# A change to a kernel

A Trainium2 kernel in raw Bass. Each change is traced through the code before it is run; then its result is given, and at the end why.

## The inputs

The reference program's inputs, by name, type and shape:

~~~text
x: float32 [8, 256, 144]
cond_1152: float32 [8, 144]
L0_cond_w_mod: float32 [144, 864]
L0_cond_b_mod: float32 [864]
L0_cond_w_qkv: float32 [144, 432]
L0_cond_b_qkv: float32 [432]
L0_cond_g_q: float32 [9]
L0_cond_g_k: float32 [9]
L0_cond_w_proj: float32 [144, 144]
L0_cond_b_proj: float32 [144]
L0_cond_w1: float32 [144, 576]
L0_cond_b1: float32 [576]
L0_cond_w2: float32 [576, 144]
L0_cond_b2: float32 [144]
~~~

## The kernel

This version passes the check below. Parts that the changes do not touch are left out, as marked.

~~~python
from contextlib import ExitStack
import concourse.bass as bass
from concourse import mybir
F32 = mybir.dt.float32
F16 = mybir.dt.float16
I32 = mybir.dt.int32
ACT = mybir.ActivationFunctionType
ALU = mybir.AluOpType
AX = mybir.AxisListType
ds = bass.ds
B, N, H = 8, 256, 144
NH, HD = 16, 9
MLP = 4 * H
P = 128
I = N // P
QKV = 3 * H
EPS = 1e-6
JG = 4
SLOT = 32
NC = 4
CW = H // NC
KR = 3 * CW + 2
HT = H // 2
FT = 120
NF = 5
FW = [FT, FT, FT, FT, MLP - 4 * FT]
U = 8
XS, WS = 2.0 ** 4, 2.0 ** 8
QS = 2.0 ** 12
# ... lines 30 to 37 stand in the diff
    def after(self, b, name):
        return b * len(self.names) + (self.names.index(name) + 1)
class Prep:
    def __init__(self, sem, tag):
        self.pool = Steps(sem(tag + "_pool"), "z0 z1 za xm")
        self.gain = Steps(sem(tag + "_gain"), "sh qg")
        self.dve = Steps(sem(tag + "_dve"), "ssum n1 n2 rstd kn qn khi klo qhi qlo kT qT")
        self.x = Steps(sem(tag + "_x"), "xhi xlo xT")
        self.act = Steps(sem(tag + "_act"), "sq raw ln y0")
        self.pe = Steps(sem(tag + "_pe"), "kT qT")
        self.qkv = Steps(sem(tag + "_qkv"), "qkv")
        self.xpe = Steps(sem(tag + "_xpe"), "xT")
class Stats:
    def __init__(self, sem, tag, tiles):
        self.tiles = tiles
        self.of = slice(tiles.start, tiles.stop)
        self.bn = sem(tag + "_bn")
        self.act = Steps(sem(tag + "_ln"), "ln y0")
        self.root = Steps(sem(tag + "_root"), "n1 n2 rstd")
def build(nc, x, cT, w_mod, b_mod, w_qkv, g_q, g_k, w_proj, b_proj, w1, w2, b2, ident, lo_rows, out):
    with ExitStack() as ctx:
        def sb(name, shape, dt=F32):
            return ctx.enter_context(nc.sbuf_tensor(name, shape, dt))
        def sem(name):
            return ctx.enter_context(nc.semaphore(name))
        id32 = sb("id32", [P, P])
        id16 = sb("id16", [P, P], F16)
        lo_row = sb("lo_row", [KR, 1])
        eps = sb("eps", [P, 1])
        c_sb = sb("c_sb", [HT, 2, B])
# ... lines 68 to 74 stand in the diff
        mbc = sb("mbc", [P, B, MODS * H])
        gqk = sb("gqk", [P, 2, HD])
# ... lines 77 to 86 left out
        wq_m = sb("wq_m", [KR, NC, 2 * NH])
        wq_h = sb("wq_h", [KR, NC, QKV], F16)
# ... lines 89 to 95 stand in the diff
        ly = sb("ly", [P, B * I])
        y0 = sb("y0", [P, B * I])
        nt = sb("nt", [P, B * I])
        rstd = sb("rstd", [P, B * I])
# ... lines 100 to 103 left out
        xT = sb("xT", [KR, NC, N], F16)
# ... lines 105 to 117 left out
        kT = [sb(f"kT{i}", [P, JG, N], F16) for i in range(2)]
# ... lines 119 to 123 left out
        pTs = sb("pTs", [P, NP, 4 * N])
        pT = [pTs[:, i, :].rearrange("p (g n) -> p g n", g=4) for i in range(NP)]
        wm_sb = pTs[0:HT].rearrange("p i n -> p (i n)")[:, 0:12 * H].rearrange("p (h n) -> p h n", h=2)
# ... lines 127 to 139 stand in the diff
        nt2 = sb("nt2", [P, B * I])
        minus_half = sb("minus_half", [P, T])
# ... lines 142 to 148 left out
        hT, zT, yo = [], [], []
# ... lines 150 to 158 left out
        w1_f = late[0:KR, at // 2:at // 2 + NC * MLP].rearrange("p (c n) -> p c n", c=NC)
        w1_h = late[0:KR, at - NC * MLP // 2:at].bitcast(F16).rearrange("p (c n) -> p c n", c=NC)
        ps_s = ctx.enter_context(nc.psum_tensor("ps_s", [P, 4, 512], F32))
        ps_o = ctx.enter_context(nc.psum_tensor("ps_o", [P, 2, 512], F32))
# ... lines 163 to 169 stand in the diff
        zeroed = sem("zeroed")
        ones_set = sem("ones_set")
# ... lines 172 to 178 stand in the diff
        set_act = Steps(sem("set_act"), "c_e")
        set_pe = sem("set_pe")
        pre = Prep(sem, "pre")
        gen_pe = sem("gen_pe")
        gen_max = sem("gen_max")
# ... lines 184 to 198 stand in the diff
        ln2_T = Steps(sem("ln2_T"), "zT0 zT1")
        stat2 = sem("stat2")
        root_dve = Steps(sem("root_dve"), "n1 n2 rstd")
# ... lines 202 to 208 stand in the diff
        fin_dve = Steps(sem("fin_dve"), "yg0 yo0 yg1 yo1")
        stored = [sem(f"stored{i}") for i in range(2)]
# ... lines 211 to 216 stand in the diff
            return S is prep and (not isinstance(b, int) or b > 0)
        def two_before(b):
            return not isinstance(b, int) or b > 1
        def needs_max(eng):
            eng.wait_ge(set_dve.sem, set_dve.after(0, "flag"))
            return eng.value_load(flag[0:1, 0:1], min_val=0, max_val=1)
        @block.sync
        def _(sp):
            sp.dma_start(c_sb[:], cT).then_inc(ld_c, 16)
            sp.dma_start(wm_sb, w_mod).then_inc(ld_wm, 16)
            sp.dma_start(id32[:], ident).then_inc(ld_id, 16)
            sp.dma_start(xall[:], x.rearrange("b (p i) c -> p b (i c)", i=I)).then_inc(ld_x, 16)
# ... lines 229 to 241 stand in the diff
                             yo[k % 2]).then_inc(stored[k % 2], 16)
            for n in range(2):
                sp.wait_ge(fin_dve.sem, fin_dve.after(NB - 1, f"yo{n}"))
                sp.dma_start(out[B - 2 + n].rearrange("(p i) c -> p (i c)", i=I),
                             yo[(NB - 1) % 2][:, n, :]).then_inc(stored[(NB - 1) % 2], 16)
            sp.wait_ge(stored[0], 16 * (NB // 2))
            sp.wait_ge(stored[1], 16 * (NB // 2 + 1))
        @block.gpsimd
        def _(pool):
# ... lines 251 to 259 left out
            for i in range(2):
                nc.gpsimd.memset(v[i][:, :, :, HD:HD + 1], 1.0 / UNSCALE).then_inc(ones_set, 1)
# ... lines 262 to 267 stand in the diff
                nc.gpsimd.tensor_tensor(z[:], z[:], rstd[:, ds(b * I, I)].unsqueeze(2).broadcast_to([P, I, H]),
                                        ALU.mult).then_inc(S.pool.sem, 1)
            def modulate(b, S):
# ... lines 271 to 275 left out
                nc.gpsimd.tensor_tensor(xa[:], z[:], mb(b, A1), ALU.mult).then_inc(S.pool.sem, 1)
                pool.wait_ge(S.pool.sem, S.pool.after(b, "za"))
# ... lines 278 to 285 stand in the diff
                nc.gpsimd.tensor_copy(qst[:, :, 3 * HD:3 * HD + 3],
                                      shift[:, ds(b, 1), :].rearrange("p o (t s) -> p (o t) s", s=3)
# ... lines 288 to 291 left out
                nc.gpsimd.tensor_tensor(qg[:], qn[:], gbc[:].rearrange("p (o h) d -> p o (h d)", o=1)
                                        .broadcast_to([P, I, H]), ALU.mult).then_inc(S.gain.sem, 1)
            def v_slots(b, par):
                pool.wait_ge(prep.act.sem, prep.act.after(b, "raw"))
                if two_before(b):
                    pool.wait_ge(summed, (b - 1) * U)
                nc.gpsimd.tensor_copy(v[par][:, :, :, 0:HD],
                                      raw[:, :, 2 * H:3 * H].rearrange("p i (h d) -> p i h d", d=HD)).then_inc(v_in, 1)
            with pool.If(needs_max(pool) == 1):
                pool.wait_ge(first_stats.root.sem, first_stats.root.after(0, "rstd"))
                pool.wait_ge(gen_stats.root.sem, gen_stats.root.after(0, "rstd"))
# ... lines 303 to 310 left out
            pool.wait_ge(first_stats.root.sem, first_stats.root.after(0, "rstd"))
# ... lines 312 to 314 left out
            modulate(1, prep)
# ... lines 316 to 344 stand in the diff
            iteration(B - 3, 1, norms=False)
# ... lines 346 to 352 stand in the diff
                return mbc[:, 2 * k:2 * k + 2, r * H:(r + 1) * H].unsqueeze(2).broadcast_to([P, 2, I, H])
            def modulate2(k):
# ... lines 355 to 357 left out
                nc.gpsimd.tensor_tensor(by_batch(z2a), by_batch(z2), m2(k, A2), ALU.mult).then_inc(ln2_mod.sem, 1)
                pool.wait_ge(ln2_mod.sem, ln2_mod.after(k, "za"))
# ... lines 360 to 372 stand in the diff
            nc.gpsimd.tensor_tensor(y2[:, EARLY:], ly2[:, EARLY:], minus_half[:], ALU.pow).then_inc(root_pool, 1)
            modulate2(3)
        @block.scalar
        def _(act):
            act.dma_start(gqk[:, 0, :], g_q.rearrange("(o c) -> o c", o=1).broadcast_to([P, HD])).then_inc(ld_g, 16)
            act.dma_start(gqk[:, 1, :], g_k.rearrange("(o c) -> o c", o=1).broadcast_to([P, HD])).then_inc(ld_g, 16)
            act.preload_act_table_set("natural_log_exp_and_others")
# ... lines 380 to 387 stand in the diff
                nc.scalar.activation(ly[:, S.of], mv[:, S.of, 1], ACT.Ln, bias=eps[:, 0:1]).then_inc(S.act.sem, 1)
# ... lines 389 to 391 left out
            def squares(b, S):
# ... lines 393 to 395 left out
                nc.scalar.activation(sq[:], ps_x[:, :, 0:2 * H], ACT.Square, scale=UNSCALE / 3.0).then_inc(S.act.sem, 1)
            def raw_out(b, S):
# ... lines 398 to 400 left out
                nc.scalar.activation(raw[:], ps_x[:, :, 0:QKV], ACT.Copy).then_inc(S.act.sem, 1)
# ... lines 402 to 406 left out
                    act.wait_ge(S.dve.sem, S.dve.after(b - 1, "rstd"))
# ... lines 408 to 420 left out
            def exponentials(n, u):
                act.wait_ge(scored, n * U + u + 1)
                if is_later(n) or u >= NP:
                    act.wait_ge(summed, n * U + (u - NP + 1))
                nc.scalar.activation(pT[u % NP].rearrange("p g n -> p (g n)"),
                                     ps_s[:, 2 * (u % 2):2 * (u % 2) + 2, :].rearrange("p a n -> p (a n)"),
# ... lines 427 to 433 stand in the diff
                act.wait_ge(root_act.sem, root_act.after(0, "ln"))
                nc.scalar.activation(y2[:, 0:EARLY], ly2[:, 0:EARLY], ACT.Exp, scale=-0.5).then_inc(root_act.sem, 1)
            def iteration(n, par, first=False, makes=True, ahead=True):
                exponentials(n, 0)
                if makes:
                    squares(n + 1, prep)
                    raw_out(n + 1, prep)
                if not first:
                    output(n - 1, 3, 1 - par)
# ... lines 443 to 453 stand in the diff
                exponentials(n, 6)
# ... lines 455 to 461 stand in the diff
            iteration(B - 2, 0, ahead=False)
            iteration(B - 1, 1, makes=False, ahead=False)
            act.preload_act_table_set("gelu_apprx_tanh_and_others")
            output(B - 1, 3, 1)
            for k in range(NB):
                for f in range(NF):
                    act.wait_ge(hid_pe, NF * k + f + 1)
                    if k >= 2:
                        act.wait_ge(y_pe, 2 * (k - 1))
                    nc.scalar.activation(hT[k % 2][0:FW[f], f, :], ps_s[0:FW[f], (NF * k + f) % 4, :],
                                         ACT.Gelu_apprx_tanh, scale=UNSCALE).then_inc(gelued, 1)
        @block.vector
        def _(dve):
            D = set_dve
# ... lines 476 to 481 stand in the diff
            nc.vector.reciprocal(c_s[:], c_e[:]).then_inc(D.sem, 1)
            done("c2")
            nc.vector.tensor_tensor(c_s[:], c_s[:], c_sb[:], ALU.mult).then_inc(D.sem, 1)
            dve.wait_ge(ld_g, 32)
            nc.vector.tensor_tensor(gp[:], gqk[:, 0, :], gqk[:, 1, :], ALU.mult).then_inc(D.sem, 1)
            done("gp")
            nc.vector.tensor_scalar(gneg[:], gp[:], -1.0, None, ALU.mult).then_inc(D.sem, 1)
            done("gneg")
            nc.vector.tensor_tensor(gabs[:], gp[:], gneg[:], ALU.max).then_inc(D.sem, 1)
            done("gabs")
            nc.vector.tensor_reduce(gmax[:], gabs[:], AX.X, ALU.max).then_inc(D.sem, 1)
            done("gmax")
            nc.vector.tensor_scalar(gsafe[:], gmax[:], 1e-30, None, ALU.max).then_inc(D.sem, 1)
            done("gsafe")
            nc.vector.reciprocal(ginv[:], gsafe[:]).then_inc(D.sem, 1)
# ... lines 497 to 499 left out
            nc.vector.tensor_scalar(escale[:], gsafe[:], 1.0 / (3.0 * QS * QS), None, ALU.mult).then_inc(D.sem, 1)
            nc.vector.tensor_scalar(flagf[:], gmax[:], SAFE_BOUND / 3.0, None, ALU.is_gt).then_inc(D.sem, 1)
            done("flagf")
            nc.vector.tensor_copy(flag[:], flagf[:]).then_inc(D.sem, 1)
            xi = xall[:].rearrange("p b (i c) -> p (b i) c", i=I)
            def x_stats(S):
                for t in S.tiles:
                    nc.vector.bn_stats(bst[:, t, :], xi[:, t, :]).then_inc(S.bn, 1)
            def x_aggregate(S):
                dve.wait_ge(S.bn, len(S.tiles))
                for t in S.tiles:
                    nc.vector.bn_aggr(mv[:, t, :], bst[:, t, :]).then_inc(S.bn, 1)
            def x_newton(S):
                dve.wait_ge(S.act.sem, S.act.after(0, "y0"))
                newton(nc, dve, S.root, 0, nt[:, S.of], y0[:, S.of], mv[:, S.of, 1], rstd[:, S.of])
            dve.wait_ge(ld_x, 16)
            x_stats(first_stats)
# ... lines 517 to 523 stand in the diff
            m3 = mod[:].rearrange("b (a k h) -> b a k h", a=2, k=3)
# ... lines 525 to 531 stand in the diff
            nc.vector.tensor_reduce(wq_m[:], wh, AX.X, ALU.add).then_inc(D.sem, 1)
            x_newton(first_stats)
            done("mean")
            nc.vector.scalar_tensor_tensor(wh, wq_m[:].unsqueeze(3).broadcast_to([KR, NC, 2 * NH, HD]), -1.0 / HD, wh,
                                           ALU.mult, ALU.add).then_inc(D.sem, 1)
            done("centred")
            nc.vector.tensor_scalar(wq_h[:], wq_f, WS, lo_row[:, 0:1], ALU.mult, ALU.mult).then_inc(D.sem, 1)
            done("wq_h")
            nc.vector.scalar_tensor_tensor(wq[:], wq_f, WS, wq_h[:], ALU.mult, ALU.subtract).then_inc(D.sem, 1)
            def stack(b, S):
                dve.wait_ge(S.pool.sem, S.pool.after(b, "xm"))
                if is_later(b, S):
                    dve.wait_ge(S.xpe.sem, S.xpe.after(b - 1, "xT"))
                xc = xm[:].rearrange("p i (c w) -> p (i c) w", w=CW)
                slots = xst[:, :, 0:3 * CW].rearrange("p t (s w) -> p t s w", w=CW)
                if not is_later(b, S):
                    dve.wait_ge(ones_set, 6)
                nc.vector.tensor_copy(slots[:, :, 0:3:2, :], xc.unsqueeze(2).broadcast_to([P, I * NC, 2, CW])
# ... lines 550 to 556 stand in the diff
                nc.vector.tensor_copy(xT[:], bank[0:KR]).then_inc(S.x.sem, 1)
            def sums(b, S):
                dve.wait_ge(S.act.sem, S.act.after(b, "sq"))
                nc.vector.tensor_reduce(ssum[:], sq[:].rearrange("p i (h d) -> p (i h) d", d=HD), AX.X, ALU.add
                                        ).then_inc(S.dve.sem, 1)
            def norm_qk(b, S):
                dve.wait_ge(S.act.sem, S.act.after(b, "y0"))
                newton(nc, dve, S.dve, b, qnt[:], qy0[:], ssum[:], qrs[:])
                dve.wait_ge(S.dve.sem, S.dve.after(b, "rstd"))
# ... lines 566 to 575 left out
                    dve.wait_ge(S.pe.sem, S.pe.after(b - 1, "kT"))
# ... lines 577 to 583 left out
            def split_q(b, S):
                dve.wait_ge(S.gain.sem, S.gain.after(b, "qg"))
                qh = qg[:].rearrange("p i (h d) -> p (i h) d", d=HD)
                slots = qst[:, :, 0:3 * HD].rearrange("p t (s d) -> p t s d", d=HD)
                nc.vector.tensor_copy(slots[:, :, 0:3:2, :], qh.unsqueeze(2).broadcast_to([P, I * NH, 2, HD])
                                      ).then_inc(S.dve.sem, 1)
                dve.wait_ge(S.dve.sem, S.dve.after(b, "qhi"))
                nc.vector.tensor_tensor(slots[:, :, 1, :], qh, slots[:, :, 0, :], ALU.subtract).then_inc(S.dve.sem, 1)
            def k_out(b, S, par):
                dve.wait_ge(S.pe.sem, S.pe.after(b, "kT"))
# ... lines 594 to 616 left out
            with dve.If(needs_max(dve) == 1):
# ... lines 618 to 620 left out
                dve.wait_ge(gen_stats.root.sem, gen_stats.root.after(0, "rstd"))
# ... lines 622 to 632 left out
            stack(0, prep)
            xT_out(0, prep)
# ... lines 635 to 641 stand in the diff
            split_q(0, prep)
# ... lines 643 to 645 left out
            def normalise(n):
                dve.wait_ge(post_pe.sem, post_pe.after(n, "otok"))
                ot = ps_x[:].rearrange("p i (h s) -> p (i h) s", s=SLOT)
                nc.vector.reciprocal(rden[:], ot[:, :, HD]).then_inc(post_dve.sem, 1)
                dve.wait_ge(post_dve.sem, post_dve.after(n, "rden"))
                nc.vector.tensor_tensor(o_tok[:], ot[:, :, 0:HD], rden[:].unsqueeze(2).broadcast_to([P, I * NH, HD]),
# ... lines 652 to 697 stand in the diff
            iteration(B - 2, 0, ahead=False)
            def standardise2(k):
                if k:
                    dve.wait_ge(ln2_mod.sem, ln2_mod.after(k - 1, "za"))
                xk = xall[:, 2 * k:2 * k + 2, :].rearrange("p b (i c) -> p (b i) c", i=I)
                for t in range(T):
                    nc.vector.tensor_scalar(z2[:, t, :], xk[:, t, :], mv2[:, T * k + t, 0:1],
                                            rstd2[:, T * k + t:T * k + t + 1],
                                            ALU.subtract, ALU.mult).then_inc(ln2_z.sem, 1)
            def stack2(k):
# ... lines 708 to 715 left out
                nc.vector.tensor_tensor(slots[:, :, 1, :], zc, slots[:, :, 0, :], ALU.subtract).then_inc(ln2_parts.sem, 1)
            def zT_out(k):
                for h in range(2):
                    dve.wait_ge(ln2_pe.sem, ln2_pe.after(k, f"zT{h}"))
                    if k >= 2:
# ... lines 721 to 727 stand in the diff
                dve.wait_ge(stat2, tiles.stop)
                r = slice(tiles.start, tiles.stop)
# ... lines 730 to 736 stand in the diff
                        dve.wait_ge(fin_dve.sem, fin_dve.after(k - 1, f"yo{n}"))
                    b = 2 * k + n
                    nc.vector.tensor_tensor(yg[:, n, :].rearrange("p (i c) -> p i c", i=I),
                                            ps_o[:, n, 0:I * H].rearrange("p (i c) -> p i c", i=I), mb(b, GM),
                                            ALU.mult).then_inc(fin_dve.sem, 1)
                    dve.wait_ge(fin_dve.sem, fin_dve.after(k, f"yg{n}"))
                    if k >= 2:
                        dve.wait_ge(stored[k % 2], 16 * (k // 2))
# ... lines 745 to 755 stand in the diff
            nc.vector.scalar_tensor_tensor(w1s[:], w1_f, WS, w1_h, ALU.mult, ALU.subtract).then_inc(w1_made, 1)
            projected(B - 2)
# ... lines 758 to 773 stand in the diff
            dve.wait_ge(root_pool, 2)
# ... lines 775 to 781 stand in the diff
            zT_out(3)
# ... lines 783 to 785 left out
        def _(pe):
            pe.wait_ge(ld_wm, 16)
            pe.wait_ge(set_dve.sem, set_dve.after(0, "c_s"))
            for a in range(2):
                for h in range(2):
                    mm = nc.tensor.matmul(ps_s[0:B, a, 0:3 * H], c_s[:, h, :], wm_sb[:, h, a * 3 * H:(a + 1) * 3 * H],
# ... lines 792 to 798 stand in the diff
                        tr = nc.tensor.transpose(bank[0:KR, c, i * P:(i + 1) * P], xst[:, i * NC + c, 0:KR], id16[:])
                tr.then_inc(S.xpe.sem, 1)
            def make_qkv(b, S):
                pe.wait_ge(S.x.sem, S.x.after(b, "xT"))
                for i in range(I):
                    for c in range(NC):
                        mm = nc.tensor.matmul(ps_x[:, i, 0:QKV], xT[:, c, i * P:(i + 1) * P], wq[:, c, :],
                                              start=(c == 0), stop=(c == NC - 1))
                mm.then_inc(S.qkv.sem, 1)
# ... lines 808 to 825 left out
            with pe.If(needs_max(pe) == 1):
                with pe.Fori(0, B) as b:
# ... lines 828 to 834 left out
                    for m in range(I * NH // 2):
# ... lines 836 to 838 left out
                        for g in range(2):
                            j, rows = 2 * (m % 8 // 4) + g, row_group(m % 4)
                            mm = nc.tensor.matmul(ps_x[:, m % 2, g * N:(g + 1) * N], qT[0][rows, j, i * P:(i + 1) * P],
                                                  kT[0][rows, j, :], start=True, stop=True)
                        mm.then_inc(gen_pe, 1)
# ... lines 844 to 850 stand in the diff
            def scores(n, u, par):
                hp, i = divmod(u, 2)
                if u == 0:
                    pe.wait_ge(prep.dve.sem, prep.dve.after(n, "qT"))
                if is_later(n) or u >= 2:
                    pe.wait_ge(exped, n * U + (u - 1))
                for half in range(2):
                    for a in range(2):
                        j, rows = 2 * (hp // 2) + half, row_group(2 * (hp % 2) + a)
                        mm = nc.tensor.matmul(ps_s[:, 2 * (u % 2) + a, half * N:(half + 1) * N],
                                              kT[par][rows, j, i * P:(i + 1) * P], qT[par][rows, j, :],
                                              start=True, stop=True)
                mm.then_inc(scored, 1)
            def values(n, u, par):
                j, i = divmod(u, 2)
                if u == 0:
                    pe.wait_ge(v_in, n + 1)
                pe.wait_ge(exped, n * U + (u + 1))
                if i == 0 and (is_later(n) or j >= 2):
# ... lines 870 to 876 stand in the diff
                pe.wait_ge(o_out, (n + 1) * JG)
                ot = ps_x[:].rearrange("p i (jp g0 rp g1 s) -> p i jp rp g1 g0 s", jp=2, g0=2, rp=2, g1=2)
                for i in range(I):
                    for j in range(JG):
                        tr = nc.tensor.transpose(ot[:, i, j // 2, j % 2], oT[par][:, j, i * P:(i + 1) * P], id32[:])
                tr.then_inc(post_pe.sem, 1)
            def transpose_o_tok(n):
                pe.wait_ge(post_dve.sem, post_dve.after(n, "o"))
                ov = o_tok[:].rearrange("p (i h) d -> p i (h d)", i=I)
                for c in range(2):
                    for i in range(I):
                        tr = nc.tensor.transpose(ps_x[0:HT, 0, c * N + i * P:c * N + (i + 1) * P],
                                                 ov[:, i, c * HT:(c + 1) * HT], id32[:])
                tr.then_inc(post_pe.sem, 1)
            def project(n):
# ... lines 892 to 952 stand in the diff
            iteration(B - 2, 0, ahead=False)
# ... lines 954 to 963 left out
            def hidden(k, tiles):
                pe.wait_ge(ln2_T.sem, ln2_T.after(k, "zT1"))
                for f in tiles:
# ... lines 967 to 969 left out
                    for c in range(NC):
                        mm = nc.tensor.matmul(ps_s[0:FW[f], m % 4, :], w1s[:, c, f * FT:f * FT + FW[f]], zT[k % 2][:, c, :],
                                              start=(c == 0), stop=(c == NC - 1))
# ... lines 973 to 991 stand in the diff
            values(n, 1, par)
            scores(n, 3, par)
            values(n, 2, par)
# ... lines 995 to 1004 left out
            pe.wait_ge(gated, B - 1)
# ... lines 1006 to 1008 left out
            pe.wait_ge(exped, B * U)
            hidden(0, range(0, 2))
            transpose_o(n, par)
            hidden(0, range(2, 4))
            transpose_o_tok(n)
            hidden(0, range(4, NF))
            project(n)
            pe.wait_ge(o_out, B * JG)
            mlp_out(0, range(0, 1))
            pe.wait_ge(gated, B)
            transpose_z(1)
            mlp_out(0, range(1, 2))
            for k in range(1, NB):
                hidden(k, range(NF))
# ... lines 1023 to 1025 left out
def newton(nc, dve, steps, b, t, y, var, result):
    nc.vector.scalar_tensor_tensor(t, y, HALF_STEP, y, ALU.mult, ALU.mult).then_inc(steps.sem, 1)
    dve.wait_ge(steps.sem, steps.after(b, "n1"))
    nc.vector.scalar_tensor_tensor(t, var, EPS, t, ALU.add, ALU.mult).then_inc(steps.sem, 1)
    dve.wait_ge(steps.sem, steps.after(b, "n2"))
    nc.vector.scalar_tensor_tensor(result, t, 1.5, y, ALU.add, ALU.mult).then_inc(steps.sem, 1)
# ... lines 1032 to 1075 left out
~~~

## The check

Each version is built for the chip and then run in the instruction-level simulator with its race detector on. The run must end, and the outputs must be finite and agree with the reference within bounds. A version can fail by a data race, a semaphore race, a deadlock, NaN or inf, wrong values, a read of memory that it has not written, or a refusal by the build. The simulator fills memory that was never written with NaN and refuses most reads of bytes that still belong to an earlier tile.

## Change 1, to the kernel above

~~~diff
--- before.py
+++ after.py
@@ -30,8 +30,8 @@
 UNSCALE = 1.0 / (XS * WS)
 SAFE_BOUND = 60.0
 HALF_STEP = -0.5
-MODS = 8
-A1, A2, B1, B2, GA, GM, GAB, GMB = range(MODS)
+MODS = 6
+A1, A2, B1, B2, GA, GM = range(MODS)
 class Steps:
     def __init__(self, sem, names):
         self.sem, self.names = sem, names.split()
@@ -68,7 +68,6 @@
         c_e = sb("c_e", [HT, 2, B])
         c_s = sb("c_s", [HT, 2, B])
         bm_sb = sb("bm_sb", [B, 6 * H])
-        bias2 = sb("bias2", [B, 2, H])
         mod = sb("mod", [B, 6 * H])
         mrow = sb("mrow", [B, MODS, H])
         mod_rows = nc.dram_tensor("mod_rows", [B, MODS * H], F32).ap()
@@ -89,7 +88,7 @@
         wq = sb("wq", [KR, NC, QKV], F16)
         w1s = sb("w1s", [KR, NC, MLP], F16)
         w2_sb = sb("w2_sb", [FT, NF, H])
-        wp_sb = sb("wp_sb", [HT, 2, H])
+        wp_sb = sb("wp_sb", [HT + 1, 2, H])
         xall = sb("xall", [P, B, I * H])
         bst = sb("bst", [P, B * I, 6])
         mv = sb("mv", [P, B * I, 2])
@@ -127,13 +126,11 @@
         oT = [sb(f"oT{i}", [P, JG, N]) for i in range(2)]
         rden = sb("rden", [P, I * NH])
         o_tok = sb("o_tok", [P, I * NH, HD])
-        o_ch = sb("o_ch", [HT, 2, N])
+        o_ch = sb("o_ch", [HT + 1, 2, N])
         xt = sb("xt", [P, I, H])
         NB = B // 2
         T = 2 * I
         EARLY = (NB - 1) * T
-        bst2 = sb("bst2", [P, I, 6])
-        x1 = sb("x1", [P, I, H])
         mv2 = sb("mv2", [P, B * I, 2])
         ly2 = sb("ly2", [P, B * I])
         y2 = sb("y2", [P, B * I])
@@ -163,7 +160,7 @@
         ps_x = ctx.enter_context(nc.psum_tensor("ps_x", [P, 2, 512], F32))
         def bank16(i, c=4):
             return ps_x[:, i, :].bitcast(F16).rearrange("p (c n) -> p c n", c=c)
-        first_o = ps_o[:, 0, :].bitcast(F16).rearrange("p (c n) -> p c n", c=NC)
+        x_bank = ps_o[:, 0, :].bitcast(F16).rearrange("p (c n) -> p c n", c=NC)
         ld_c, ld_wm, ld_x, ld_wq, ld_id, ld_g, ld_w, ld_w1, ld_b = (
             sem(s) for s in "ld_c ld_wm ld_x ld_wq ld_id ld_g ld_w ld_w1 ld_b".split())
         rows_out = sem("rows_out")
@@ -172,7 +169,7 @@
         mod_bc = [sem(f"mod_bc{b}") for b in range(B)]
         w1_made = sem("w1_made")
         set_dve = Steps(sem("set_dve"), "eps c1 c2 c_s gp gneg gabs gmax gsafe ginv gbc escale flagf flag "
-                        "id16 mod mA mB mG mGB mean centred wq_h wq")
+                        "id16 mod mA mB mG mean centred wq_h wq")
         first_stats = Stats(sem, "first_stats", range(2 * I))
         rest_stats = Stats(sem, "rest_stats", range(2 * I, B * I))
         gen_stats = Stats(sem, "gen_stats", range(2 * I, B * I))
@@ -184,15 +181,16 @@
         gen_dve = Steps(sem("gen_dve"), "s0 hi r1 mid r2 lo")
         prep = Prep(sem, "prep")
         v_in = sem("v_in")
-        biased = sem("biased")
         scored = sem("scored")
         exped = sem("exped")
         summed = sem("summed")
         o_out = sem("o_out")
         post_pe = Steps(sem("post_pe"), "otok och proj")
-        post_dve = Steps(sem("post_dve"), "rden o och x1 bn0 bn1 bs")
+        post_dve = Steps(sem("post_dve"), "rden o och x1 bn0 bn1")
         gated = sem("gated")
-        kept = sem("kept")
+        b2_row = sem("b2_row")
+        o_ones = sem("o_ones")
+        h_ones = sem("h_ones")
         ln2_z = Steps(sem("ln2_z"), "z0 z1 z2 z3")
         ln2_mod = Steps(sem("ln2_mod"), "za zm")
         ln2_parts = Steps(sem("ln2_parts"), "zhi zlo")
@@ -202,7 +200,6 @@
         root_act = Steps(sem("root_act"), "ln y0")
         root_pool = sem("root_pool")
         ln2_pe = Steps(sem("ln2_pe"), "zT0 zT1")
-        res_pool = sem("res_pool")
         hid_pe = sem("hid_pe")
         gelued = sem("gelued")
         y_pe = sem("y_pe")
@@ -211,6 +208,8 @@
         block = ctx.enter_context(nc.Block())
         def xb(b):
             return xall[:, ds(b, 1), :].rearrange("p o (i c) -> p (o i) c", i=I)
+        def proj_bank(n):
+            return ps_o[:, 0, :] if n < B - 2 else ps_x[:, 1, :]
         def mb(b, k):
             return mbc[:, ds(b, 1), k * H:(k + 1) * H].broadcast_to([P, I, H])
         def is_later(b, S=prep):
@@ -229,13 +228,16 @@
             sp.dma_start(wq_f, w_qkv).then_inc(ld_wq, 16)
             sp.dma_start(lo_row[:], lo_rows).then_inc(ld_wq, 16)
             sp.dma_start(w2_sb[:], w2).then_inc(ld_w, 16)
-            sp.dma_start(wp_sb[:], w_proj).then_inc(ld_w, 16)
-            sp.wait_ge(set_dve.sem, set_dve.after(0, "mGB"))
+            sp.dma_start(wp_sb[0:HT], w_proj).then_inc(ld_w, 16)
+            sp.dma_start(wp_sb[HT:HT + 1, 0, :], b_proj.rearrange("(o c) -> o c", o=1)).then_inc(ld_w, 16)
+            sp.wait_ge(set_dve.sem, set_dve.after(0, "mG"))
             sp.dma_start(mod_rows, mrow[:].rearrange("b m h -> b (m h)")).then_inc(rows_out, 16)
             sp.wait_ge(rows_out, 16)
             for b in range(B):
                 sp.dma_start(mbc[:, b, :], mod_rows[b:b + 1, :].broadcast_to([P, MODS * H])).then_inc(mod_bc[b], 16)
             sp.dma_start(w1_f, w1).then_inc(ld_w1, 16)
+            sp.wait_ge(ld_w, 48)
+            sp.dma_start(w2_sb[FW[-1]:FW[-1] + 1, NF - 1, :], b2.rearrange("(o c) -> o c", o=1)).then_inc(b2_row, 16)
             for k in range(NB - 1):
                 sp.wait_ge(fin_dve.sem, fin_dve.after(k, "yo1"))
                 sp.dma_start(out[2 * k:2 * k + 2].rearrange("b (p i) c -> p b (i c)", i=I),
@@ -262,6 +264,12 @@
             def standardise(b, S):
                 if is_later(b, S):
                     pool.wait_ge(S.pool.sem, S.pool.after(b - 1, "za"))
+                if S is prep:
+                    for i in range(I):
+                        t = b * I + i
+                        nc.gpsimd.tensor_scalar(z[:, i, :], xall[:, b, i * H:(i + 1) * H], mv[:, t, 0:1], rstd[:, t:t + 1],
+                                                ALU.subtract, ALU.mult).then_inc(S.pool.sem, 1)
+                    return
                 nc.gpsimd.tensor_tensor(z[:], xb(b), mv[:, ds(b * I, I), 0:1].broadcast_to([P, I, H]),
                                         ALU.subtract).then_inc(S.pool.sem, 1)
                 pool.wait_ge(S.pool.sem, S.pool.after(b, "z0"))
@@ -278,8 +286,6 @@
                 if is_later(b, S):
                     pool.wait_ge(S.x.sem, S.x.after(b - 1, "xlo"))
                 nc.gpsimd.tensor_tensor(xm[:], xa[:], mb(b, B1), ALU.add).then_inc(S.pool.sem, 1)
-            def bias_in(b):
-                nc.gpsimd.tensor_tensor(xb(b), xb(b), mb(b, GAB), ALU.add).then_inc(biased, 1)
             def gains(b, S):
                 if is_later(b, S):
                     pool.wait_ge(S.pe.sem, S.pe.after(b - 1, "qT"))
@@ -316,29 +322,20 @@
             pool.wait_ge(ones_set, 6)
             v_slots(0, 0)
             gains(0, prep)
-            bias_in(0)
-            bias_in(1)
             pool.wait_ge(rest_stats.root.sem, rest_stats.root.after(0, "rstd"))
             standardise(2, prep)
             modulate(2, prep)
-            bias_in(2)
-            def keep(n):
-                pool.wait_ge(post_dve.sem, post_dve.after(n, "x1"))
-                nc.gpsimd.tensor_copy(xb(n), x1[:]).then_inc(kept, 1)
-            def iteration(n, par, keeps=True, norms=True):
+            def iteration(n, par, norms=True):
                 v_slots(n + 1, 1 - par)
                 gains(n + 1, prep)
                 if norms:
                     standardise(n + 3, prep)
                     modulate(n + 3, prep)
-                    bias_in(n + 3)
-                if keeps:
-                    keep(n - 2)
-            iteration(0, 0, keeps=False)
+            iteration(0, 0)
             for b in range(4, B):
                 pool.wait_ge(mod_bc[b], 16)
-            iteration(1, 1, keeps=False)
-            with pool.Fori(1, 2) as it:
+            iteration(1, 1)
+            for it in range(1, 2):
                 iteration(it * 2, 0)
                 iteration(it * 2 + 1, 1)
             iteration(B - 4, 0)
@@ -346,7 +343,6 @@
             iteration(B - 2, 0, norms=False)
             pool.wait_ge(ld_w1, 16)
             nc.gpsimd.tensor_scalar(w1_h, w1_f, WS, lo_row[:, 0:1], ALU.mult, ALU.mult).then_inc(w1_made, 1)
-            keep(B - 3)
             def by_batch(t):
                 return t.rearrange("p (b i) c -> p b i c", i=I)
             def m2(k, r):
@@ -360,13 +356,9 @@
                 if k:
                     pool.wait_ge(ln2_parts.sem, ln2_parts.after(k - 1, "zlo"))
                 nc.gpsimd.tensor_tensor(by_batch(z2m), by_batch(z2a), m2(k, B2), ALU.add).then_inc(ln2_mod.sem, 1)
-                xk = xall[:, 2 * k:2 * k + 2, :].rearrange("p b (i c) -> p b i c", i=I)
-                nc.gpsimd.tensor_tensor(xk, xk, m2(k, GMB), ALU.add).then_inc(res_pool, 1)
             modulate2(0)
-            keep(B - 2)
             modulate2(1)
             modulate2(2)
-            keep(B - 1)
             pool.wait_ge(stat2, B * I)
             nc.gpsimd.tensor_scalar(ly2[:, EARLY:], mv2[:, EARLY:, 1], EPS, None, ALU.add).then_inc(root_pool, 1)
             pool.wait_ge(root_pool, 1)
@@ -380,8 +372,6 @@
             act.wait_ge(ld_c, 16)
             nc.scalar.activation(c_e[:], c_sb[:], ACT.Exp, scale=-1.0).then_inc(set_act.sem, 1)
             act.dma_start(bm_sb[:], b_mod.rearrange("(o c) -> o c", o=1).broadcast_to([B, 6 * H])).then_inc(ld_b, 16)
-            act.dma_start(bias2[:, 0, :], b_proj.rearrange("(o c) -> o c", o=1).broadcast_to([B, H])).then_inc(ld_b, 16)
-            act.dma_start(bias2[:, 1, :], b2.rearrange("(o c) -> o c", o=1).broadcast_to([B, H])).then_inc(ld_b, 16)
             act.wait_ge(set_dve.sem, set_dve.after(0, "eps"))
             def x_roots(S):
                 act.wait_ge(S.bn, 2 * len(S.tiles))
@@ -427,7 +417,7 @@
                                      ACT.Exp, scale=escale[:, 0:1]).then_inc(exped, 1)
             def output(n, j, par):
                 act.wait_ge(summed, n * U + (2 * j + 2))
-                nc.scalar.activation(oT[par][:, j, :], ps_o[:, j % 2, 0:N], ACT.Copy).then_inc(o_out, 1)
+                nc.scalar.activation(oT[par][:, j, :], ps_o[:, 1, (j % 2) * N:(j % 2 + 1) * N], ACT.Copy).then_inc(o_out, 1)
             def early_roots():
                 act.wait_ge(stat2, EARLY)
                 nc.scalar.activation(ly2[:, 0:EARLY], mv2[:, 0:EARLY, 1], ACT.Ln, bias=eps[:, 0:1]).then_inc(root_act.sem, 1)
@@ -443,11 +433,11 @@
                 if makes:
                     roots(n + 1, prep)
                 exponentials(n, 1)
-                if not makes:
-                    early_roots()
                 exponentials(n, 2)
                 output(n, 0, par)
                 exponentials(n, 3)
+                if not makes:
+                    early_roots()
                 exponentials(n, 4)
                 output(n, 1, par)
                 exponentials(n, 5)
@@ -455,7 +445,7 @@
                 output(n, 2, par)
                 exponentials(n, 7)
             iteration(0, 0, first=True)
-            with act.Fori(0, (B - 4) // 2) as it:
+            for it in range((B - 4) // 2):
                 iteration(it * 2 + 1, 1)
                 iteration(it * 2 + 2, 0)
             iteration(B - 3, 1)
@@ -476,6 +466,8 @@
             def done(name):
                 dve.wait_ge(D.sem, D.after(0, name))
             nc.vector.memset(eps[:], EPS).then_inc(D.sem, 1)
+            nc.vector.memset(o_ch[64:HT + 1], 1.0).then_inc(o_ones, 1)
+            nc.vector.memset(hT[0][FW[-1]:FW[-1] + 1, NF - 1, :], 1.0).then_inc(h_ones, 1)
             dve.wait_ge(set_act.sem, set_act.after(0, "c_e"))
             nc.vector.tensor_scalar(c_e[:], c_e[:], 1.0, None, ALU.add).then_inc(D.sem, 1)
             done("c1")
@@ -517,7 +509,7 @@
             dve.wait_ge(ld_id, 16)
             nc.vector.tensor_copy(id16[:], id32[:]).then_inc(D.sem, 1)
             dve.wait_ge(set_pe, 1)
-            dve.wait_ge(ld_b, 48)
+            dve.wait_ge(ld_b, 16)
             nc.vector.tensor_tensor(mod[:].rearrange("b (a n) -> b a n", a=2), ps_s[0:B, 0:2, 0:3 * H],
                                     bm_sb[:].rearrange("b (a n) -> b a n", a=2), ALU.add).then_inc(D.sem, 1)
             done("mod")
@@ -525,7 +517,6 @@
             nc.vector.tensor_scalar(mrow[:, A1:A1 + 2, :], m3[:, :, 1, :], 1.0, XS, ALU.add, ALU.mult).then_inc(D.sem, 1)
             nc.vector.tensor_scalar(mrow[:, B1:B1 + 2, :], m3[:, :, 0, :], XS, None, ALU.mult).then_inc(D.sem, 1)
             nc.vector.tensor_copy(mrow[:, GA:GA + 2, :], m3[:, :, 2, :]).then_inc(D.sem, 1)
-            nc.vector.tensor_tensor(mrow[:, GAB:GAB + 2, :], m3[:, :, 2, :], bias2[:], ALU.mult).then_inc(D.sem, 1)
             x_aggregate(first_stats)
             dve.wait_ge(ld_wq, 32)
             wh = wq_f[:, :, 0:2 * H].rearrange("p c (h d) -> p c h d", d=HD)
@@ -550,7 +541,7 @@
                                       ).then_inc(S.x.sem, 1)
                 dve.wait_ge(S.x.sem, S.x.after(b, "xhi"))
                 nc.vector.tensor_tensor(slots[:, :, 1, :], xc, slots[:, :, 0, :], ALU.subtract).then_inc(S.x.sem, 1)
-            def xT_out(b, S, bank=bank16(1)):
+            def xT_out(b, S, bank=x_bank):
                 dve.wait_ge(S.xpe.sem, S.xpe.after(b, "xT"))
                 if is_later(b, S):
                     dve.wait_ge(S.qkv.sem, S.qkv.after(b - 1, "qkv"))
@@ -635,7 +626,7 @@
             x_stats(rest_stats)
             stack(1, prep)
             sums(0, prep)
-            xT_out(1, prep, first_o)
+            xT_out(1, prep)
             x_aggregate(rest_stats)
             norm_qk(0, prep)
             split_k(0, prep)
@@ -652,46 +643,45 @@
                                         ALU.mult).then_inc(post_dve.sem, 1)
             def channels(n):
                 dve.wait_ge(post_pe.sem, post_pe.after(n, "och"))
-                nc.vector.tensor_copy(o_ch[:], ps_x[0:HT, 0, :].rearrange("p (c n) -> p c n", c=2)).then_inc(post_dve.sem, 1)
+                nc.vector.tensor_copy(o_ch[0:HT], ps_x[0:HT, 0, :].rearrange("p (c n) -> p c n", c=2)).then_inc(post_dve.sem, 1)
             def projected(n):
                 dve.wait_ge(post_pe.sem, post_pe.after(n, "proj"))
-                nc.vector.tensor_tensor(xt[:], ps_x[:, 1, 0:I * H].rearrange("p (i c) -> p i c", i=I), mb(n, GA),
+                nc.vector.tensor_tensor(xt[:], proj_bank(n)[:, 0:I * H].rearrange("p (i c) -> p i c", i=I), mb(n, GA),
                                         ALU.mult).then_inc(gated, 1)
             def residual(n):
                 dve.wait_ge(gated, n + 1)
-                dve.wait_ge(biased, n + 1)
-                dve.wait_ge(kept, n)
-                nc.vector.tensor_tensor(x1[:], xb(n), xt[:], ALU.add).then_inc(post_dve.sem, 1)
+                nc.vector.tensor_tensor(xb(n), xb(n), xt[:], ALU.add).then_inc(post_dve.sem, 1)
                 dve.wait_ge(post_dve.sem, post_dve.after(n, "x1"))
                 for i in range(I):
-                    nc.vector.bn_stats(bst2[:, i, :], x1[:, i, :]).then_inc(post_dve.sem, 1)
-                dve.wait_ge(post_dve.sem, post_dve.after(n, "bn1"))
-                nc.vector.tensor_copy(bst[:, ds(n * I, I), :], bst2[:]).then_inc(post_dve.sem, 1)
+                    nc.vector.bn_stats(bst[:, n * I + i, :], xall[:, n, i * H:(i + 1) * H]).then_inc(post_dve.sem, 1)
             def iteration(n, par, first=False, makes=True, ahead=True):
+                if ahead and not first:
+                    stack(n + 2, prep)
                 if makes:
                     sums(n + 1, prep)
-                if ahead:
+                if ahead and first:
                     stack(n + 2, prep)
+                if n >= 2:
+                    projected(n - 2)
                 if makes:
                     norm_qk(n + 1, prep)
                 if not first:
                     normalise(n - 1)
                 if makes:
                     split_k(n + 1, prep)
-                if makes:
-                    split_q(n + 1, prep)
-                if ahead:
-                    xT_out(n + 2, prep)
                 if not first:
                     channels(n - 1)
                 if makes:
+                    split_q(n + 1, prep)
                     k_out(n + 1, prep, 1 - par)
                     q_out(n + 1, prep, 1 - par)
-                if not first:
-                    projected(n - 1)
-                    residual(n - 1)
+                if ahead:
+                    xT_out(n + 2, prep)
+                if n >= 2:
+                    residual(n - 2)
+            dve.wait_ge(o_ones, 1)
             iteration(0, 0, first=True)
-            with dve.Fori(0, (B - 4) // 2) as it:
+            for it in range((B - 4) // 2):
                 iteration(it * 2 + 1, 1)
                 iteration(it * 2 + 2, 0)
             iteration(B - 3, 1)
@@ -721,7 +711,7 @@
                         dve.wait_ge(hid_pe, NF * (k - 1))
                     nc.vector.tensor_copy(zT[k % 2][:, 2 * h:2 * h + 2, :], bank16(h, 2)[0:KR]).then_inc(ln2_T.sem, 1)
             def aggregate(tiles):
-                dve.wait_ge(post_dve.sem, post_dve.after((tiles.stop - 1) // I, "bs"))
+                dve.wait_ge(post_dve.sem, post_dve.after((tiles.stop - 1) // I, "bn1"))
                 for t in tiles:
                     nc.vector.bn_aggr(mv2[:, t, :], bst[:, t, :]).then_inc(stat2, 1)
             def roots(part, tiles):
@@ -730,7 +720,6 @@
                 newton(nc, dve, root_dve, part, nt2[:, r], y2[:, r], mv2[:, r, 1], rstd2[:, r])
                 dve.wait_ge(root_dve.sem, root_dve.after(part, "rstd"))
             def final(k):
-                dve.wait_ge(res_pool, k + 1)
                 for n in range(2):
                     dve.wait_ge(y_pe, 2 * k + n + 1)
                     if k:
@@ -745,11 +734,12 @@
                     nc.vector.tensor_tensor(yo[k % 2][:, n, :], yg[:, n, :], xall[:, b, :], ALU.add
                                             ).then_inc(fin_dve.sem, 1)
             early, late_tiles = range(EARLY), range(EARLY, B * I)
+            projected(B - 3)
+            normalise(B - 2)
+            residual(B - 3)
             aggregate(early)
-            normalise(B - 2)
             dve.wait_ge(root_act.sem, root_act.after(0, "y0"))
             roots(0, early)
-            dve.wait_ge(kept, 2)
             standardise2(0)
             channels(B - 2)
             dve.wait_ge(w1_made, 1)
@@ -758,16 +748,15 @@
             stack2(0)
             residual(B - 2)
             zT_out(0)
-            dve.wait_ge(kept, 4)
             standardise2(1)
             normalise(B - 1)
             stack2(1)
             channels(B - 1)
-            dve.wait_ge(kept, 6)
             standardise2(2)
             projected(B - 1)
             residual(B - 1)
             dve.wait_ge(w1_made, 2)
+            nc.vector.memset(hT[1][FW[-1]:FW[-1] + 1, NF - 1, :], 1.0).then_inc(h_ones, 1)
             zT_out(1)
             stack2(2)
             aggregate(late_tiles)
@@ -775,7 +764,6 @@
             roots(1, late_tiles)
             final(0)
             zT_out(2)
-            dve.wait_ge(kept, B)
             standardise2(3)
             stack2(3)
             final(1)
@@ -792,7 +780,7 @@
                                           start=(h == 0), stop=(h == 1))
             mm.then_inc(set_pe, 1)
             pe.wait_ge(set_dve.sem, set_dve.after(0, "wq"))
-            def transpose_x(b, S, bank=bank16(1)):
+            def transpose_x(b, S, bank=x_bank):
                 pe.wait_ge(S.x.sem, S.x.after(b, "xlo"))
                 for c in range(NC):
                     for i in range(I):
@@ -844,7 +832,7 @@
                 pe.wait_ge(gen_dve.sem, gen_dve.after(B - 1, "lo"))
             transpose_x(0, prep)
             make_qkv(0, prep)
-            transpose_x(1, prep, first_o)
+            transpose_x(1, prep)
             qkv_used(0, prep)
             transpose_k(0, prep)
             transpose_q(0, prep)
@@ -870,7 +858,7 @@
                     pe.wait_ge(o_out, n * JG + (j - 1))
                 for g in range(4):
                     h = 8 * (j // 2) + 4 * (g % 2) + 2 * (j % 2) + g // 2
-                    mm = nc.tensor.matmul(ps_o[SLOT * g:SLOT * (g + 1), j % 2, 0:N], v[par][:, i, h, :],
+                    mm = nc.tensor.matmul(ps_o[SLOT * g:SLOT * (g + 1), 1, (j % 2) * N:(j % 2 + 1) * N], v[par][:, i, h, :],
                                           pT[u % NP][:, g, :], start=(i == 0), stop=(i == I - 1))
                 mm.then_inc(summed, 1)
             def transpose_o(n, par):
@@ -892,61 +880,57 @@
                 pe.wait_ge(post_dve.sem, post_dve.after(n, "och"))
                 for i in range(I):
                     for c in range(2):
-                        mm = nc.tensor.matmul(ps_x[:, 1, i * H:(i + 1) * H], o_ch[:, c, i * P:(i + 1) * P], wp_sb[:, c, :],
+                        k = HT + 1 - c
+                        mm = nc.tensor.matmul(proj_bank(n)[:, i * H:(i + 1) * H], o_ch[0:k, c, i * P:(i + 1) * P], wp_sb[0:k, c, :],
                                               start=(c == 0), stop=(c == 1))
                 mm.then_inc(post_pe.sem, 1)
             def iteration(n, par, first=False, makes=True, ahead=True):
                 if not first:
                     values(n - 1, 7, 1 - par)
                 scores(n, 1, par)
+                if n >= 2:
+                    project(n - 2)
                 values(n, 0, par)
                 scores(n, 2, par)
                 if makes:
                     qkv_used(n + 1, prep)
                 if not first:
                     transpose_o(n - 1, 1 - par)
+                if ahead:
+                    if n >= 2:
+                        pe.wait_ge(gated, n - 1)
+                    transpose_x(n + 2, prep)
                 values(n, 1, par)
                 scores(n, 3, par)
                 values(n, 2, par)
+                scores(n, 4, par)
                 if not first:
                     transpose_o_tok(n - 1)
-                if ahead:
-                    transpose_x(n + 2, prep)
-                scores(n, 4, par)
                 values(n, 3, par)
                 scores(n, 5, par)
                 if makes:
-                    if ahead:
-                        pe.wait_ge(prep.x.sem, prep.x.after(n + 2, "xT"))
-                    else:
-                        pe.wait_ge(post_dve.sem, post_dve.after(n - 1, "o"))
                     transpose_k(n + 1, prep)
                 values(n, 4, par)
+                scores(n, 6, par)
                 if makes:
                     if not first:
                         pe.wait_ge(post_dve.sem, post_dve.after(n - 1, "och"))
                     transpose_q(n + 1, prep)
-                scores(n, 6, par)
-                if not first:
-                    if makes:
-                        pe.wait_ge(prep.dve.sem, prep.dve.after(n + 1, "kT"))
-                    project(n - 1)
                 values(n, 5, par)
                 scores(n, 7, par)
                 if makes:
                     scores(n + 1, 0, 1 - par)
+                values(n, 6, par)
                 if ahead:
-                    if not first:
-                        pe.wait_ge(gated, n)
                     pe.wait_ge(prep.dve.sem, prep.dve.after(n + 1, "qT"))
                     make_qkv(n + 2, prep)
-                values(n, 6, par)
-            pe.wait_ge(ld_w, 32)
+            pe.wait_ge(ld_w, 48)
+            pe.wait_ge(o_ones, 1)
             pe.wait_ge(prep.dve.sem, prep.dve.after(0, "qT"))
             make_qkv(1, prep)
             scores(0, 0, 0)
             iteration(0, 0, first=True)
-            with pe.Fori(0, (B - 4) // 2) as it:
+            for it in range((B - 4) // 2):
                 iteration(it * 2 + 1, 1)
                 iteration(it * 2 + 2, 0)
             iteration(B - 3, 1)
@@ -973,19 +957,23 @@
                     mm.then_inc(hid_pe, 1)
             def mlp_out(k, batches=range(2)):
                 pe.wait_ge(gelued, NF * (k + 1))
+                if k < 2:
+                    pe.wait_ge(h_ones, k + 1)
+                    pe.wait_ge(b2_row, 16)
                 for n in batches:
                     if k:
                         pe.wait_ge(fin_dve.sem, fin_dve.after(k - 1, f"yg{n}"))
                     for i in range(I):
                         t = n * I + i
                         for f in range(NF):
-                            mm = nc.tensor.matmul(ps_o[:, n, i * H:(i + 1) * H], hT[k % 2][0:FW[f], f, t * P:(t + 1) * P],
-                                                  w2_sb[0:FW[f], f, :], start=(f == 0), stop=(f == NF - 1))
+                            r = FW[f] + (f == NF - 1)
+                            mm = nc.tensor.matmul(ps_o[:, n, i * H:(i + 1) * H], hT[k % 2][0:r, f, t * P:(t + 1) * P],
+                                                  w2_sb[0:r, f, :], start=(f == 0), stop=(f == NF - 1))
                     mm.then_inc(y_pe, 1)
             n, par = B - 1, 1
             values(n - 1, 7, 1 - par)
             scores(n, 1, par)
-            pe.wait_ge(gated, n - 1)
+            project(n - 2)
             values(n, 0, par)
             scores(n, 2, par)
             transpose_o(n - 1, 1 - par)
~~~

### Trace

1. Hunks in diff order.
 - `MODS` goes from 8 to 6. `bias2`, `bst2`, `x1`, `biased`, `kept`, `res_pool` and the names `mGB` and `bs` go.
 - `wp_sb` and `o_ch` gain a partition (73). `x_bank` is `ps_o` bank 0; `proj_bank` is `ps_o` bank 0 for n < 6, else `ps_x` bank 1.
 - `post_dve` becomes `"rden o och x1 bn0 bn1"`. `b2_row`, `o_ones` and `h_ones` are new.
 - SP loads `b_proj` into row 72 of `wp_sb` and `b2` into row 96 of `w2_sb`.
 - Pool standardises with `tensor_scalar` per tile; bias and keep work goes; loops unroll.
 - ACT reads attention outputs from halves of `ps_o` bank 1; `early_roots` moves.
 - DVE adds memsets, writes the residual in place, and delays `projected` and `residual` to n - 2.
 - PE delays `project` to n - 2, moves the transposes, and adds the bias rows to both output products.

2. Bias rows. `FW[-1]` = 576 - 480 = 96, so `b2` lands on row 96. SP waits `ld_w` 48 (`w2`, `w_proj` and `b_proj`) before overwriting that row, so the full `w2` load cannot land later. PE waits `b2_row` 16 in `mlp_out`. The projection uses `k = HT + 1 - c`: 73 rows for c = 0 and 72 for c = 1. Row 72 of `wp_sb[:, 0]` is loaded, and `memset(o_ch[64:HT + 1], 1.0)` sets row 72. PE waits `ld_w` 48 and `o_ones` 1. `channels` rewrites only rows 0 to 71, after DVE itself waits `o_ones`. These bytes are all written before they are read.

3. Ones in `hT`. The two memsets raise `h_ones` to 1 and then 2; `mlp_out(0)` waits 1 and `mlp_out(1)` waits 2. GELU writes rows 0 to 95 of the last block, so row 96 remains. Where `hT[0]` is placed is in lines left out, so an alias of it cannot be judged.

4. Pool. With I = 2, the new branch gives two increments, matching the names `z0 z1`. Every prep call now has a Python b. `tensor_scalar` takes `[P, 1]` SBUF scalars and touches no PSUM. The write to `z` follows the wait for `za` of b - 1. The wait inside `modulate` is in lines left out.

5. `ps_o` bank 0. At iteration n, does `project(n - 2)` overwrite x data not yet copied? `transpose_x(n + 1)` filled it in iteration n - 1, and `make_qkv(n + 1)` at the end of that iteration waits `xT`, so the copy is done. Next, `transpose_x(n + 2)` waits `gated` n - 1, the count after `projected(n - 2)`. For `project(5)` in the tail, the wait for `och` of 5 comes after DVE's `projected(4)` in program order. This closes, provided that the counts are reached.

6. `ps_o` bank 1. Old j = 0 and j = 1 had separate banks; now they share one, at columns 0 to 255 and 256 to 511. `values(n, 2)` waits `exped` n·8 + 3, and for j = 1 only `o_out` n·4 when n is later. ACT runs `exponentials(n, 2)`, which gives that count, and then `output(n, 0)`. Is PE's write of half 1 ordered after ACT's read of half 0? No wait does this: `o_out` n·4 + 1 is asked for only at j = 2. The bytes are disjoint, but the Trainium skill's PSUM page says that a TensorE write and a ScalarE read of one bank and quadrant collide even at different columns. This is a possible fault from iteration 0 on. It depends on overlap in time, or on the detector judging by bank rather than by bytes.

7. Accumulation in that bank: u = 0 and 1 finish half 0 before u = 2 starts half 1. The later start clears only bits, so finished sums stay.

8. `post_pe` counts, `"otok och proj"`. Iteration 1 gives `transpose_o(0)` = 1 and `transpose_o_tok(0)` = 2. Iteration 2 issues `project(0)` = 3 before `transpose_o(1)` = 4. `after(0, "proj")` = 3 and `after(1, "otok")` = 4 agree. The delay by one iteration keeps this sequence in order.

9. `post_dve` counts. `after` returns `b * len(self.names) + (self.names.index(name) + 1)`, with six names: rden(0) = 1, o(0) = 2, och(0) = 3, x1(0) = 4, bn0(0) = 5, bn1(0) = 6, rden(1) = 7, o(1) = 8. Does DVE issue them in that order?
 - Iteration 0: `first=True` and n < 2, so no increments; count 0.
 - Iteration 1: `normalise(0)` gives rden = 1, its wait for 1 passes, o = 2. `channels(0)` gives 3. `if n >= 2: residual(n - 2)` is skipped.
 - Iteration 2: `projected(0)` increments `gated`, not `post_dve`. `normalise(1)` issues the reciprocal, count 4, and then `dve.wait_ge(post_dve.sem, post_dve.after(n, "rden"))`, which asks for 7.

10. Can anything raise 4 to 7? The missing three are x1, bn0 and bn1 of batch 0, from `residual(0)`. That call stands at the end of the same DVE iteration, behind the blocked wait. Every `post_dve` increment in the printed code is DVE's; Pool's old `keep` only waited on it. DVE therefore waits on itself for ever.

11. Consequences: PE's `transpose_o_tok(1)` waits `after(1, "o")` = 8, also unreachable, and PE stops there. ACT and Pool stop later for lack of inputs. The tail repeats the pattern, with `normalise(B - 2)` before `residual(B - 3)`.

12. In-place residual: `xb(n)` and `bst` are reused on DVE long after the first statistics, with Pool's read of x ordered through the prep chain. No further fault arises here.

13. Weighing. The self-wait of DVE in iteration 2 is certain on every schedule: count 4 against a wait for 7. The shared bank of step 6 is met earlier, but touches disjoint bytes and needs a detector that judges banks. The forecast is a hang in DVE's `normalise(1)`, with a PSUM bank conflict as the second possibility.

Verdict before the run: it deadlocks (chance of passing: 3 in 100).

### Result

The version failed with a data race.

~~~text
PsumBankConflict: PSUM bank conflict (core 0): Activation READ(ps_o) and the earlier PE WRITE(ps_o) both use PSUM bank 5, partitions 0-31, and nothing orders them: the earlier instruction is PE instruction #85 and engine Activation is only synchronized with PE instructions through #80.
Prior Instruction I-1940 :  PE Matmult wait:S[exped]>=3 out=[dt.float32@ps_o_set+768:[[1024, 32], [1, 256]]] in=[dt.float32@pTs_set+2048:[[4096, 128], [1, 256]], dt.float32@v0_set+64:[[1024, 128], [1, 32]]] start_tensor_calc=True stop_tensor_calc=False tile_size=(128, 32) tile_position=(0, 0) 
Current Instruction I-464 : ACT Activation wait:S[summed]>=2 out=[dt.float32@oT0_set:[[1024, 128], [1, 256]]] in=[dt.float32@ps_o_set+512:[[1024, 128], [1, 256]], 0, 1, 0] func=ActivationFunctionType.Copy  update:S[o_out]++1
~~~

## Trying a fix

Step 6 found this: the `exped` >= 3 write at `ps_o` + 768 is `values(0, 2)`, the `summed` >= 2 read at + 512 is `output(0, 0)`. Each pair must await the previous `output`. Steps 9 and 10's hang stands behind it; residual steps need their own counter.

~~~diff
--- before.py
+++ after.py
@@ -187,5 +187,6 @@
         o_out = sem("o_out")
         post_pe = Steps(sem("post_pe"), "otok och proj")
-        post_dve = Steps(sem("post_dve"), "rden o och x1 bn0 bn1")
+        post_dve = Steps(sem("post_dve"), "rden o och")
+        res_dve = Steps(sem("res_dve"), "x1 bn0 bn1")
         gated = sem("gated")
         b2_row = sem("b2_row")
@@ -651,8 +652,8 @@
             def residual(n):
                 dve.wait_ge(gated, n + 1)
-                nc.vector.tensor_tensor(xb(n), xb(n), xt[:], ALU.add).then_inc(post_dve.sem, 1)
-                dve.wait_ge(post_dve.sem, post_dve.after(n, "x1"))
+                nc.vector.tensor_tensor(xb(n), xb(n), xt[:], ALU.add).then_inc(res_dve.sem, 1)
+                dve.wait_ge(res_dve.sem, res_dve.after(n, "x1"))
                 for i in range(I):
-                    nc.vector.bn_stats(bst[:, n * I + i, :], xall[:, n, i * H:(i + 1) * H]).then_inc(post_dve.sem, 1)
+                    nc.vector.bn_stats(bst[:, n * I + i, :], xall[:, n, i * H:(i + 1) * H]).then_inc(res_dve.sem, 1)
             def iteration(n, par, first=False, makes=True, ahead=True):
                 if ahead and not first:
@@ -712,5 +713,5 @@
                     nc.vector.tensor_copy(zT[k % 2][:, 2 * h:2 * h + 2, :], bank16(h, 2)[0:KR]).then_inc(ln2_T.sem, 1)
             def aggregate(tiles):
-                dve.wait_ge(post_dve.sem, post_dve.after((tiles.stop - 1) // I, "bn1"))
+                dve.wait_ge(res_dve.sem, res_dve.after((tiles.stop - 1) // I, "bn1"))
                 for t in tiles:
                     nc.vector.bn_aggr(mv2[:, t, :], bst[:, t, :]).then_inc(stat2, 1)
@@ -855,6 +856,6 @@
                     pe.wait_ge(v_in, n + 1)
                 pe.wait_ge(exped, n * U + (u + 1))
-                if i == 0 and (is_later(n) or j >= 2):
-                    pe.wait_ge(o_out, n * JG + (j - 1))
+                if i == 0 and (is_later(n) or j >= 1):
+                    pe.wait_ge(o_out, n * JG + j)
                 for g in range(4):
                     h = 8 * (j // 2) + 4 * (g % 2) + 2 * (j % 2) + g // 2
~~~

Before each new pair PE now waits for `o_out` n * 4 + j, so the previous read of bank 1 has ended. ACT reaches that read from scores and values already issued, so no cycle appears. With three names, `post_dve` gives rden(1) = 4, as issued, and `residual` counts 1 to 3 separately. The remaining risk is another fault behind these two, such as an alias of `hT` in lines left out. Chance of passing: 70 in 100.

The patched version passed the check.

The check passed, with no race, hang or wrong value; the patched version was not run on a chip. The patch cures both faults, but no run tested the bank waits and the `res_dve` hunks apart. The forecast's "each new pair" has one exception, n = 0 with j = 0, which has no earlier `output` to wait for. What is given up is the overlap of one half's write with the other half's copy, which was the fault itself.

## Why change 1 failed

The rule is the PSUM page's in the Trainium skill, and the message's: two engines on one bank and quadrant collide, disjoint columns included. A chip that overlaps them raises `PSUM_COLLISION` and may return wrong data, so it would be harmed.

Before the change, `ps_o[:, j % 2, 0:N]` gave neighbouring j separate banks, and `n * JG + (j - 1)` guarded the reuse of each.

The trace in hindsight. Step 6 had the pair, the missing wait and the rule. Step 13 went wrong in ranking it below the hang, and so the forecast named the wrong fault as the first. It said that the shared bank "touches disjoint bytes and needs a detector that judges banks". That doubt was unchecked: the PSUM page guards by bank and quadrant, not by address. Of the two conditions in step 6, the second held: the detector judges by bank. The first, overlap in time, was not needed, since the message objects that "nothing orders them". The pair stands in iteration 0, before the iteration 2 hang.

Steps 9 and 10 recount correctly. That hang was never seen in a run, because the race stopped the version first. The patched version lacks it, since `residual` has its own counter and `post_dve` now counts in the order in which DVE issues.

To carry over. When a change packs outputs that had separate PSUM banks into columns of one bank, check that each engine's accesses, reads and writes alike, are ordered against every other engine's accesses to that bank and quadrant, not only to the same bytes. Rank an unordered pair met in the first iteration above a later hang.
